# A change to a kernel

A Trainium2 kernel in Tile for eight cores. Each change is traced through the code before it is run; then its result is given, and at the end why.

## The inputs

From the reference program:

~~~python
kernel_name = 'mk_prb_d1_jaxref_r2_24aaca'
_drawn_inputs = setup_float32
def setup_float32(seed: int=0):
    np.random.seed(seed)
    _w = jnp.asarray
    def _L0_attn_setup():
        import jax, jax.numpy as jnp
        import numpy as np
        EMB = 512
        HEADS = 16
        HEAD_DIM = EMB // HEADS
        key = jax.random.key(0)
        ks = jax.random.split(key, 5)
        B, N = (2, 1024)
        x = jax.random.normal(ks[0], (B, N, EMB), dtype=jnp.float32)
        lim_qkv = 1.0 / np.sqrt(EMB)
        qkv_w = jax.random.uniform(ks[1], (3 * EMB, EMB), minval=-lim_qkv, maxval=lim_qkv, dtype=jnp.float32)
        qkv_b = jax.random.uniform(ks[2], (3 * EMB,), minval=-lim_qkv, maxval=lim_qkv, dtype=jnp.float32)
        proj_w = jax.random.uniform(ks[3], (EMB, EMB), minval=-lim_qkv, maxval=lim_qkv, dtype=jnp.float32)
        proj_b = jax.random.uniform(ks[4], (EMB,), minval=-lim_qkv, maxval=lim_qkv, dtype=jnp.float32)
        return {'x': x, 'qkv_w': qkv_w, 'qkv_b': qkv_b, 'proj_w': proj_w, 'proj_b': proj_b}
    _L0_attn_in = _L0_attn_setup()
    def _L0_ffn_setup():
        import jax, jax.numpy as jnp
        import numpy as np
        TOP_K = 2
        key = jax.random.key(0)
        ks = jax.random.split(key, 6)
        B, S, D, E = (8, 2048, 512, 8)
        s = 1.0 / np.sqrt(D)
        return {'x': jax.random.normal(ks[0], (B, S, D), dtype=jnp.float32), 'Wr': jax.random.normal(ks[1], (D, E), dtype=jnp.float32) * s, 'br': jnp.zeros((E,), dtype=jnp.float32), 'W1': jax.random.normal(ks[2], (E, D, D), dtype=jnp.float32) * s, 'b1': jnp.zeros((E, D), dtype=jnp.float32), 'W2': jax.random.normal(ks[3], (E, D, D), dtype=jnp.float32) * s, 'b2': jnp.zeros((E, D), dtype=jnp.float32)}
    _L0_ffn_in = _L0_ffn_setup()
    _d = {'L0_attn_x': _L0_attn_in['x'], 'L0_attn_qkv_w': _L0_attn_in['qkv_w'], 'L0_attn_qkv_b': _L0_attn_in['qkv_b'], 'L0_attn_proj_w': _L0_attn_in['proj_w'], 'L0_attn_proj_b': _L0_attn_in['proj_b'], 'L0_ffn_Wr': _L0_ffn_in['Wr'], 'L0_ffn_br': _L0_ffn_in['br'], 'L0_ffn_W1': _L0_ffn_in['W1'], 'L0_ffn_b1': _L0_ffn_in['b1'], 'L0_ffn_W2': _L0_ffn_in['W2'], 'L0_ffn_b2': _L0_ffn_in['b2']}
    _x0 = _d['L0_attn_x']
    _d['L0_attn_x'] = jax.random.normal(jax.random.fold_in(jax.random.key(0), 1), (4, 2048, 512), dtype=_x0.dtype)
    del _x0
    return _d
def setup_float32(seed=0):
    import zlib
    import numpy as np
    out = dict(_drawn_inputs(seed))
    spreads = {'L0_ffn_br': (0.0, 0.1), 'L0_ffn_b1': (0.0, 0.1), 'L0_ffn_b2': (0.0, 0.1)}
    factors = {'L0_attn_qkv_w': 3.531, 'L0_attn_qkv_b': 4.175, 'L0_attn_proj_b': 3.037}
    for name, (base, spread) in spreads.items():
        noise = np.random.default_rng([zlib.crc32(name.encode()), seed]).standard_normal(out[name].shape)
        drawn = base * np.exp(spread * noise) if base else spread * noise
        out[name] = jnp.asarray(drawn.astype(out[name].dtype))
    for name, factor in factors.items():
        out[name] = (out[name] * factor).astype(out[name].dtype)
    return out
def setup_inputs():
    return {k: jnp.asarray(v).astype(jnp.bfloat16) for k, v in setup_float32(0).items()}
~~~

## The kernel

This version passes the check below.

~~~python
import concourse.bass as bass
import concourse.tile as tile
from contextlib import ExitStack
from concourse import masks, mybir
F32 = mybir.dt.float32
BF16 = mybir.dt.bfloat16
I32 = mybir.dt.int32
U32 = mybir.dt.uint32
AF = mybir.ActivationFunctionType
ALU = mybir.AluOpType
AX = mybir.AxisListType
ACT = mybir.EngineType.Activation
PE = mybir.EngineType.PE
DVE = mybir.EngineType.DVE
PSUM = bass.MemoryType.PSUM
D = 512
OWN = 1024
QC = 256
EPS = 1e-5
SCALE = 32 ** -0.5
GAMMA = 70.0
def input_shard_spec():
    return {"L0_attn_x": (("core_a", "core_b"), None, None)}
def kernel(tc: tile.TileContext, ins: dict, outs: list) -> None:
    nc = tc.nc
    ins = {k: v[tuple(slice(None) for _ in v.shape)] for k, v in ins.items()}
    x = ins["L0_attn_x"]
    qkv_w, qkv_b = ins["L0_attn_qkv_w"], ins["L0_attn_qkv_b"]
    proj_w, proj_b = ins["L0_attn_proj_w"], ins["L0_attn_proj_b"]
    Wr, br = ins["L0_ffn_Wr"], ins["L0_ffn_br"]
    W1, b1 = ins["L0_ffn_W1"], ins["L0_ffn_b1"]
    W2, b2 = ins["L0_ffn_W2"], ins["L0_ffn_b2"]
    out = outs[0][:, :, :].flatten_outer_dims()
    pid = nc.sync.partition_id()
    half = pid % 2
    base_own = nc.sync.snap(half * OWN)
    base_oth = nc.sync.snap(OWN - half * OWN)
    with ExitStack() as st:
        st.enter_context(tc.manual_schedule(engines={PE, ACT, DVE}))
        const = st.enter_context(tc.tile_pool(name="const", bufs=1))
        work = st.enter_context(tc.tile_pool(name="work", bufs=2))
        lnp = st.enter_context(tc.tile_pool(name="lnp", bufs=3))
        pp = st.enter_context(tc.tile_pool(name="pp", bufs=4))
        pap = st.enter_context(tc.tile_pool(name="pap", bufs=4))
        shp = st.enter_context(tc.tile_pool(name="shp", bufs=1))
        qp = st.enter_context(tc.tile_pool(name="qp", bufs=6))
        xt = [const.tile([128, 2, D], BF16, name=f"x{i}") for i in range(4)]
        xt += [shp.tile([128, 2, D], BF16, name=f"x{i}", offset=16 * 1024 + (i - 4) * 2048) for i in range(4, 8)]
        def load_x(eng, i, bases):
            src = x[0, bass.ds(bases[i // 4] + (i % 4) * 256, 256), :]
            eng.dma_start(out=xt[i][:], in_=src.rearrange("(t p) d -> p t d", p=128))
        qw_v = qkv_w.rearrange("(b p) d -> p b d", p=128)
        wraw = shp.tile([128, 12, D], BF16, name="wraw", offset=0)
        praw = shp.tile([128, 4, D], BF16, name="praw", offset=12 * 1024)
        bases = [base_own, base_oth]
        nc.scalar.dma_start(out=wraw[:, 4, :], in_=qw_v[:, 4, :])
        for i in range(8):
            load_x(nc.sync, i, bases)
        epst = const.tile([128, 1], F32, name="epst")
        nc.gpsimd.memset(epst[:], EPS)
        warm = const.tile([128, 1], F32, name="warm")
        nc.scalar.activation(warm[:], epst[:], AF.Sqrt)
        ident = const.tile([128, 128], BF16, name="ident")
        masks.make_identity(nc, ident[:])
        qb = const.tile([128, 12], BF16, name="qb")
        nc.scalar.dma_start(out=qb[:], in_=qkv_b.rearrange("(b p) -> p b", p=128))
        nc.scalar.dma_start(out=wraw[:, 0, :], in_=qw_v[:, 0, :])
        for b in (8, 9):
            nc.scalar.dma_start(out=wraw[:, b, :], in_=qw_v[:, b, :])
        bvb = const.tile([128, D], BF16, name="bvb")
        nc.scalar.dma_start(out=bvb[:], in_=qkv_b[1024:1536].unsqueeze(0).broadcast_to([128, D]))
        x0r = const.tile([1, D], BF16, name="x0r")
        nc.sync.dma_start(out=x0r[:], in_=x[0, 0:1, :])
        x0c = const.tile([128, 4], BF16, name="x0c")
        nc.sync.dma_start(out=x0c[:], in_=x[0, 0, :].rearrange("(k p) -> p k", p=128))
        wr = const.tile([128, 4, 8], BF16, name="wr")
        nc.sync.dma_start(out=wr[:], in_=Wr.rearrange("(k p) e -> p k e", p=128))
        brr = const.tile([1, 8], BF16, name="brr")
        nc.sync.dma_start(out=brr[:], in_=br.unsqueeze(0))
        for g in range(1, 4):
            for part in range(3):
                if part < 2 or g > 1:
                    nc.sync.dma_start(out=wraw[:, part * 4 + g, :], in_=qw_v[:, part * 4 + g, :])
        nc.sync.dma_start(out=praw[:], in_=proj_w.rearrange("(b p) d -> p b d", p=128))
        onesb = const.tile([128, 128], BF16, name="onesb")
        nc.gpsimd.memset(onesb[:], 1.0)
        halves = const.tile([128, 32], BF16, name="halves")
        nc.gpsimd.memset(halves[:], 0.5)
        selr = const.tile([128, 128], BF16, name="selr")
        nc.gpsimd.memset(selr[:], 0.0)
        blk = const.tile([128, 128], BF16, name="blk")
        nc.gpsimd.memset(blk[:], 0.0)
        for j in range(4):
            nc.gpsimd.memset(selr[32 * j:32 * j + 1, :], 1.0)
            nc.gpsimd.memset(blk[32 * j:32 * j + 32, 32 * j:32 * j + 32], 1.0)
        sel3 = const.tile([3, 128], BF16, name="sel3")
        nc.gpsimd.memset(sel3[:], 1.0)
        nc.gpsimd.memset(sel3[0:1, :], 2.0)
        qbf = const.tile([128, 8], F32, name="qbf")
        xnT = [const.tile([128, 4, 256], BF16, name=f"xnT{i}") for i in range(8)]
        xn, mvs, sds = {}, {}, {}
        def ln_stats(i):
            st6 = lnp.tile([128, 2, 6], F32, name="st6")
            mvs[i] = lnp.tile([128, 2, 2], F32, name="mv")
            sds[i] = lnp.tile([128, 2], F32, name="sd")
            for t in range(2):
                nc.vector.bn_stats(st6[:, t, :], xt[i][:, t, :])
                nc.vector.bn_aggr(mvs[i][:, t, :], st6[:, t, :])
        def ln_sqrt(i):
            nc.scalar.activation(sds[i][:], mvs[i][:, :, 1], AF.Sqrt, bias=epst[:])
        def ln_apply(i):
            rs = lnp.tile([128, 2], F32, name="rs")
            nm = lnp.tile([128, 2], F32, name="nm")
            nc.vector.reciprocal(rs[:], sds[i][:])
            nc.vector.scalar_tensor_tensor(nm[:], mvs[i][:, :, 0], -1.0, rs[:], op0=ALU.mult, op1=ALU.mult)
            xn[i] = lnp.tile([128, 2, D], BF16, name="xn")
            nc.gpsimd.tensor_scalar(xn[i][:, 0, :], xt[i][:, 0, :], rs[:, 0:1], nm[:, 0:1], op0=ALU.mult, op1=ALU.add)
            nc.gpsimd.tensor_scalar(xn[i][:, 1, :], xt[i][:, 1, :], rs[:, 1:2], nm[:, 1:2], op0=ALU.mult, op1=ALU.add)
        def transpose_pair(ps, i):
            for t in range(2):
                for k in range(4):
                    nc.tensor.transpose(ps[:, k, t * 128:t * 128 + 128], xn[i][:, t, k * 128:k * 128 + 128], ident[:])
            yield
            nc.scalar.copy(xnT[i][:], ps)
        wT = const.tile([128, 12, 4, 128], BF16, name="wT")
        pT = const.tile([128, 4, D], BF16, name="pT")
        def w_transpose(ps, blks, cp):
            ps = ps.rearrange("p (j k c) -> p j k c", j=2, k=4)
            for j, b in enumerate(blks):
                for k in range(4):
                    nc.tensor.transpose(ps[:, j, k, :], wraw[:, b, k * 128:k * 128 + 128], ident[:])
            yield
            for j, b in enumerate(blks):
                cp(wT[:, b], ps[:, j])
        def p_transpose(ps, k0):
            ps = ps.rearrange("p (k c) -> p k c", k=2)
            for k in range(2):
                for b in range(4):
                    nc.tensor.transpose(ps[:, k, b * 128:b * 128 + 128], praw[:, b, (k0 + k) * 128:(k0 + k) * 128 + 128], ident[:])
            yield
            nc.vector.tensor_copy(pT[:, k0:k0 + 2, :], ps)
        QT, CR, sqq = {}, {}, {}
        KT = [[const.tile([128, 512], BF16, name=f"KT{g}_{i}") for i in range(4)] for g in range(4)]
        V = [[const.tile([128, 2, 256], BF16, name=f"V{g}_{i}") for i in range(8)] for g in range(2)]
        kmx = [const.tile([128, 8], F32, name=f"kmx{g}") for g in range(4)]
        k2 = [const.tile([128, 1], F32, name=f"k2_{g}") for g in range(4)]
        sqk = {}
        def q_proj(ps, c, g):
            for k in range(4):
                nc.tensor.matmul(ps, wT[:, g, k, :], xnT[c][:, k, :], start=k == 0, stop=k == 3)
            yield
            QT[c, g] = qp.tile([128, QC], BF16, name="QT")
            nc.vector.tensor_scalar(QT[c, g][:], ps, qbf[:, g:g + 1], None, op0=ALU.add)
            sqq[c, g] = work.tile([128, QC], BF16, name="sqq")
            nc.gpsimd.tensor_tensor(sqq[c, g][:], QT[c, g][:], QT[c, g][:], op=ALU.mult)
        def q_shift(ps, c, g):
            nc.tensor.matmul(ps, blk[:], sqq[c, g][:], start=True, stop=True)
            yield
            b = work.tile([128, QC], F32, name="qn")
            nc.vector.tensor_scalar(b[:], ps, k2[g][:], None, op0=ALU.mult)
            nc.vector.tensor_scalar(b[:].bitcast(I32), b[:].bitcast(I32), 1, None, op0=ALU.logical_shift_right)
            nc.vector.tensor_scalar(b[:].bitcast(I32), b[:].bitcast(I32), float(0x1FC00100), None, op0=ALU.add)
            CR[c, g] = qp.tile([128, QC], BF16, name="CR")
            nc.vector.tensor_scalar(CR[c, g][:], b[:], -1.01 / SCALE, GAMMA / SCALE, op0=ALU.mult, op1=ALU.add)
        def k_proj(ps, g, i, on_act=False):
            for k in range(4):
                nc.tensor.matmul(ps, wT[:, 4 + g, k, :], xnT[i][:, k, :], start=k == 0, stop=k == 3)
            yield
            dst = KT[g][i // 2][:, (i % 2) * 256:(i % 2) * 256 + 256]
            if on_act:
                nc.scalar.activation(dst, ps, AF.Identity, bias=qbf[:, 4 + g:5 + g])
            else:
                nc.vector.tensor_scalar(dst, ps, qbf[:, 4 + g:5 + g], None, op0=ALU.add)
            if not on_act:
                k_sq(g, i)
        def k_sq(g, i):
            dst = KT[g][i // 2][:, (i % 2) * 256:(i % 2) * 256 + 256]
            sqk[g, i] = work.tile([128, 256], BF16, name="sqk", bufs=4)
            nc.gpsimd.tensor_tensor(sqk[g, i][:], dst, dst, op=ALU.mult)
        def k_norm(ps, g, i):
            nc.tensor.matmul(ps, blk[:], sqk[g, i][:], start=True, stop=True)
            yield
            nc.vector.tensor_reduce(kmx[g][:, i:i + 1], ps, op=ALU.max, axis=AX.X)
            if i == 7:
                k_max(g)
        def k_max(g):
            nc.vector.tensor_reduce(k2[g][:], kmx[g][:], op=ALU.max, axis=AX.X)
            nc.vector.tensor_scalar(k2[g][:], k2[g][:], SCALE * SCALE, None, op0=ALU.mult)
        def v_proj(ps, gp, i, on_act=False):
            ps = ps.rearrange("p (t c) -> p t c", t=2)
            w = wT[:, 8 + 2 * gp:10 + 2 * gp].rearrange("p g k c -> p k g c")
            for t in range(2):
                for k in range(4):
                    nc.tensor.matmul(ps[:, t, :].rearrange("p (g c) -> p g c", g=2), xnT[i][:, k, t * 128:t * 128 + 128], w[:, k],
                                     start=k == 0, stop=k == 3)
            yield
            if on_act:
                nc.scalar.copy(V[gp][i][:], ps)
                nc.gpsimd.tensor_tensor(V[gp][i][:], V[gp][i][:], bvb[:, gp * 256:gp * 256 + 256].unsqueeze(1).broadcast_to([128, 2, 256]),
                                        op=ALU.add)
                return
            nc.vector.tensor_tensor(V[gp][i][:], ps, bvb[:, gp * 256:gp * 256 + 256].unsqueeze(1).broadcast_to([128, 2, 256]),
                                    op=ALU.add)
        def routing(ps):
            st6 = const.tile([1, 6], F32, name="r_st")
            mv = const.tile([1, 2], F32, name="r_mv")
            rs = const.tile([1, 1], F32, name="r_rs")
            nc.vector.bn_stats(st6[:], x0r[:])
            nc.vector.bn_aggr(mv[:], st6[:])
            nc.scalar.activation(rs[:], mv[:, 1:2], AF.Sqrt, bias=epst[0:1, :])
            nc.vector.reciprocal(rs[:], rs[:])
            for k in range(4):
                nc.tensor.matmul(ps[0:1, 0:8], x0c[:, k:k + 1], wr[:, k, :], start=k == 0, stop=k == 3)
            for k in range(4):
                nc.tensor.matmul(ps[0:1, 8:16], onesb[:, 0:1], wr[:, k, :], start=k == 0, stop=k == 3)
            yield
            d = const.tile([1, 16], F32, name="r_d")
            nc.vector.tensor_copy(d[:], ps[0:1, 0:16])
            t1 = const.tile([1, 8], F32, name="r_t1")
            nc.vector.tensor_scalar(t1[:], d[:, 8:16], mv[:, 0:1], None, op0=ALU.mult)
            nc.vector.tensor_tensor(t1[:], d[:, 0:8], t1[:], op=ALU.subtract)
            nc.vector.tensor_scalar(t1[:], t1[:], rs[:], None, op0=ALU.mult)
            sc = const.tile([1, 8], F32, name="r_sc")
            nc.vector.tensor_tensor(sc[:], t1[:], brr[:], op=ALU.add)
            mx = const.tile([1, 8], F32, name="r_mx")
            ix = const.tile([1, 8], U32, name="r_ix")
            nc.vector.max(mx[:], sc[:])
            nc.vector.max_index(ix[:], mx[:], sc[:])
            load_experts(ix)
        w1t = [const.tile([128, 4, D], BF16, name=f"w1_{e}") for e in range(2)]
        w2t = [const.tile([128, 4, D], BF16, name=f"w2_{e}") for e in range(2)]
        b1t = [const.tile([128, 4], BF16, name=f"b1_{e}") for e in range(2)]
        b1f = [const.tile([128, 4], F32, name=f"b1f_{e}") for e in range(2)]
        brow = const.tile([3, D], BF16, name="brow")
        def load_experts(ix):
            nc.sync.dma_start(out=brow[0:1, :], in_=proj_b.unsqueeze(0))
            rr = [nc.sync.value_load(ix[0:1, e:e + 1], min_val=0, max_val=7) for e in range(2)]
            for e in range(2):
                nc.sync.dma_start(out=w1t[e][:], in_=W1[bass.ds(rr[e], 1), :, :].rearrange("o (k p) f -> p (o k) f", p=128))
                nc.sync.dma_start(out=b1t[e][:], in_=b1[bass.ds(rr[e], 1), :].rearrange("o (k p) -> p (o k)", p=128))
            for e in range(2):
                nc.sync.dma_start(out=w2t[e][:], in_=W2[bass.ds(rr[e], 1), :, :].rearrange("o (k p) f -> p (o k) f", p=128))
                nc.sync.dma_start(out=brow[1 + e:2 + e, :], in_=b2[bass.ds(rr[e], 1), :])
        HT = [const.tile([128, 2, 2, 4, 128], BF16, name=f"HT{c}") for c in range(4)]
        def ffn1(ps, e, h2, c):
            ps = ps.rearrange("p (h t q) -> p h t q", h=2, t=2)
            if h2 == 0 and c == 0:
                nc.vector.tensor_copy(b1f[e][:], b1t[e][:])
            for h in range(2):
                hb = 2 * h2 + h
                for k in range(4):
                    nc.tensor.matmul(ps[:, h].rearrange("p t q -> p (t q)"), w1t[e][:, k, hb * 128:hb * 128 + 128], xnT[c][:, k, :],
                                     start=k == 0, stop=k == 3)
            yield
            for h in range(2):
                hb = 2 * h2 + h
                nc.vector.tensor_scalar(HT[c][:, :, e, hb, :], ps[:, h], b1f[e][:, hb:hb + 1], None, op0=ALU.add)
        def gelu(c):
            sl = HT[c][:].rearrange("p a b c d -> p (a b c d)")
            nc.scalar.activation(sl, sl, AF.Gelu)
        def res(c, t):
            return HT[c][:, t].rearrange("p a b c -> p (a b c)").bitcast(F32)
        def ffn2(ps, c, t, part):
            if part == 0:
                nc.tensor.matmul(ps, sel3[:], brow[:], start=True, stop=False)
            for k in range(4):
                nc.tensor.matmul(ps, HT[c][:, t, part, k, :], w2t[part][:, k, :], start=False, stop=part == 1 and k == 3)
            yield
            if part == 1:
                nc.vector.scalar_tensor_tensor(res(c, t), ps, 0.5, xt[c][:, t, :], op0=ALU.mult, op1=ALU.add)
        OT = [const.tile([128, 4, QC], BF16, name=f"OT{c}") for c in range(4)]
        T2 = const.tile([128, QC], F32, name="T2")
        nc.gpsimd.memset(T2[:], 0.0)
        Pt, PA, S = {}, {}, {}
        def qk(n, c, g, i):
            S[n] = [psS.tile([128, 2, 512], F32, name="S") for _ in range(2)]
            for j in range(4):
                sl = slice(32 * j, 32 * j + 32)
                nc.tensor.matmul(S[n][j // 2][:, j % 2, :].rearrange("p (b q) -> p b q", b=2), selr[sl, :],
                                 CR[c, g][sl, :].unsqueeze(1).broadcast_to([32, 2, QC]),
                                 start=True, stop=False, skip_group_check=True)
            for kb in range(2):
                for j in range(4):
                    sl = slice(32 * j, 32 * j + 32)
                    o = (i % 2) * 256 + kb * 128
                    nc.tensor.matmul(S[n][j // 2][:, j % 2, kb * 256:kb * 256 + 256], KT[g][i // 2][sl, o:o + 128],
                                     QT[c, g][sl, :], start=False, stop=True, skip_group_check=True)
        def expo(n):
            Pt[n] = pp.tile([128, 4, 2, QC], BF16, name="P")
            for h in range(2):
                nc.scalar.activation(Pt[n][:, 2 * h:2 * h + 2].rearrange("p j b q -> p j (b q)"), S[n][h][:], AF.Exp, scale=SCALE)
        def padd(n):
            PA[n] = pap.tile([128, 4, QC], BF16, name="PA")
            nc.vector.tensor_tensor(PA[n][:], Pt[n][:, :, 0, :], Pt[n][:, :, 1, :], op=ALU.add)
        def av(n, g, i, acc):
            for kb in range(2):
                for j in range(4):
                    nc.tensor.matmul(acc[32 * j:32 * j + 32, 0:256], V[g // 2][i][:, kb, (g % 2) * 128 + 32 * j:(g % 2) * 128 + 32 * j + 32],
                                     Pt[n][:, j, kb, :], start=i == 0 and kb == 0, stop=i == 7 and kb == 1, skip_group_check=True)
        def sums(n, i, acc):
            for j in range(4):
                nc.tensor.matmul(acc[32 * j:32 * j + 32, 256:512], halves[:], PA[n][:, j, :],
                                 start=False, stop=i == 7, skip_group_check=True)
        def attn_end(c, g, acc, last=False):
            asb = work.tile([128, 2, QC], F32, name="asb")
            rec = work.tile([128, QC], F32, name="rec")
            nc.vector.tensor_scalar(asb[:, 1, :], acc[:, 256:512], 1e-36, None, op0=ALU.max)
            nc.vector.tensor_copy(asb[:, 0, :], acc[:, 0:256])
            for h in range(2):
                sl = slice(h * 128, h * 128 + 128)
                nc.vector.reciprocal(rec[:, sl], asb[:, 1, sl])
                (nc.vector if last else nc.gpsimd).tensor_tensor(OT[c][:, g, sl], asb[:, 0, sl], rec[:, sl], op=ALU.mult)
            nc.gpsimd.tensor_tensor(T2[:], T2[:], rec[:], op=ALU.add)
        mine = {}
        def proj(ps, c, t):
            if t == 0:
                mine[c] = work.tile([128, 2, D], BF16, name="mine")
            for k in range(4):
                nc.tensor.matmul(ps, OT[c][:, k, t * 128:t * 128 + 128], pT[:, k, :], start=k == 0, stop=k == 3)
            yield
            nc.vector.scalar_tensor_tensor(mine[c][:, t, :], ps, 0.5, res(c, t), op0=ALU.mult, op1=ALU.add)
        def emit_out(c):
            ev = shp.tile([128, 8, 2 * D], BF16, name=f"ev{c}", offset=(c % 2) * 16 * 1024)
            with tc.collective(replica_groups=[list(range(8))], shared_outs=[ev[:]], sems=1) as cc:
                (recv,) = cc.sems
                inc = cc.remote_dma_broadcast_einops(ev[:], mine[c][:].rearrange("p t d -> p (t d)"), remote_sem=recv,
                                                     repeat="R p f -> S p R f")
                cc.wait_inc(recv, inc, acquire=[ev[:]])
            for r in range(8):
                dst = out[r * OWN + c * 256:r * OWN + c * 256 + 256, :].rearrange("(t p) d -> p t d", p=128)
                nc.sync.dma_start(out=dst, in_=ev[:, r, :].rearrange("p (t d) -> p t d", t=2))
        NV = 8
        with tc.tile_pool(name="ps0", bufs=1, space=PSUM) as ps0:
            def run(*gens):
                for gen in gens:
                    next(gen)
                for gen in gens:
                    next(gen, None)
            def tl(name, shape=(128, 256), dt=F32, bufs=1):
                return ps0.tile(list(shape), dt, name=name, bufs=bufs)[:]
            run(w_transpose(tl("w", [128, 1024], BF16), [4], nc.scalar.copy))
            for i in range(13):
                if i < 8:
                    ln_stats(i)
                if 1 <= i < 9:
                    ln_apply(i - 1)
                if 4 <= i < 12:
                    k_sq(0, i - 4)
                if 5 <= i:
                    run(k_norm(tl("N", bufs=1), 0, i - 5))
                if 2 <= i < 10:
                    run(transpose_pair(tl("x", [128, 4, 256], BF16, 2), i - 2))
                if 3 <= i < 11:
                    run(k_proj(tl("K", bufs=2), 0, i - 3, on_act=True))
                if i < 8:
                    ln_sqrt(i)
                if i == 1:
                    nc.vector.tensor_copy(qbf[:], qb[:, 0:8])
                    run(w_transpose(tl("w", [128, 1024], BF16), [0, 8], nc.scalar.copy))
                if i == 3:
                    run(q_proj(tl("N", bufs=1), 0, 0))
                if i == 4:
                    run(w_transpose(tl("w", [128, 1024], BF16), [9], nc.scalar.copy))
                if i == 9:
                    rt = routing(tl("R", [1, 512]))
                    next(rt)
                    nc.scalar.activation(warm[:], epst[:], AF.Exp)
                if 5 <= i and i - 5 < NV:
                    run(v_proj(tl("V", [128, 512]), 0, i - 5, on_act=True))
            run(q_shift(tl("N", bufs=1), 0, 0))
            next(rt, None)
        psS = st.enter_context(tc.tile_pool(name="psS", bufs=3, space=PSUM, reuse_waits="tile"))
        psB = st.enter_context(tc.tile_pool(name="psB", bufs=1, space=PSUM, reuse_waits="tile"))
        bank = [psB.tile([128, 512], F32, name=f"bk{i}") for i in range(2)]
        work_q = []
        def add(due, cost, half, fn, *a):
            work_q.append((due, cost, half, fn, a))
        def h_w(bk, blks):
            return w_transpose(bk.bitcast(BF16), blks, nc.vector.tensor_copy)
        def h_p(bk, k0):
            return p_transpose(bk.bitcast(BF16), k0)
        f1 = [(e, h2, c) for e in range(2) for h2 in range(2) for c in range(4)]
        def add_q(c, g):
            add(g * 4 + c, 530, True, q_proj, c, g)
            add(g * 4 + c, 130, True, q_shift, c, g)
        for i in range(NV, 8):
            add(0, 1050, False, v_proj, 0, i)
        for g in range(3):
            add_q(1, g)
            add(4 * g + 2, 530, False, h_w, (4 + g + 1, g + 1))
            add_q(2, g)
            add_q(3, g)
            fill = []
            if g == 0:
                fill += [(260, False, h_w, (10, 11))]
            if g < 2:
                fill += [(1050, False, v_proj, 1, i) for i in range(4 * g, 4 * g + 4)]
            n1 = (5, 6, 5)[g]
            fill += [(1050, False, ffn1) + t for t in f1[:n1]]
            f1 = f1[n1:]
            if g == 2:
                fill += [(530, False, h_p, 0), (530, False, h_p, 2)]
            seq = []
            for i in range(9):
                if i >= 1:
                    seq.append((130, True, k_norm, g + 1, i - 1))
                if i < 8:
                    seq.append((530, True, k_proj, g + 1, i))
            due = 4 * g + 4 if g < 2 else 10
            fill = [(4 * g + 4 if f[2] is not ffn1 else due, *f) for f in fill]
            seq = [(4 * g + 4, *f) for f in seq]
            while seq or fill:
                m = 2 if len(seq) % 2 == 0 else 1
                for w in seq[:m] + fill[:1]:
                    add(*w)
                seq, fill = seq[m:], fill[1:]
            add_q(0, g + 1)
        for c in range(1, 4):
            add_q(c, 3)
        N = 128
        order = [(c, g, i) for g in range(4) for c in range(4) for i in range(8)]
        acc_of = lambda n: bank[(n // 8) % 2]
        qk(0, *order[0])
        credit, CT = 0, 700
        work_q.sort(key=lambda w: w[0])
        issued = {}
        pend = []
        def run_items(n, force=False):
            bk = bank[(n // 8 + (n % 8 > 1)) % 2]
            gens, h, total = [], 0, 0
            while h < 2:
                for w in work_q:
                    due, cost, half, fn, a = w
                    if pend and a != pend[0]:
                        continue
                    if fn in (k_norm, q_shift) and issued.get(a, -9) > n - 2:
                        continue
                    if fn is ffn2 and not pend and n % 8 == 1 and not force:
                        continue
                    break
                else:
                    break
                if h and (half is not True or total + cost > 700):
                    break
                work_q.remove(w)
                if fn is ffn2:
                    pend[:] = [(a[0], a[1], 1)] if a[2] == 0 else []
                if half is None:
                    fn(*a)
                    continue
                gen = fn(bk[:, h * 256:h * 256 + 256] if half else bk[:], *a)
                next(gen)
                gens.append(gen)
                if fn in (k_proj, q_proj):
                    issued[a] = n
                total += cost
                h += 1 if half else 2
            for gen in gens:
                next(gen, None)
            return total
        for n in range(N + 4):
            u, i = n // 8, n % 8
            if n == 80:
                for c in range(4):
                    gelu(c)
                for c in range(4):
                    for t in range(2):
                        for part in range(2):
                            add(12 + c, 1050 + 260 * (part == 0), False, ffn2, c, t, part)
                work_q.sort(key=lambda w: w[0])
            if n < N:
                expo(n)
            if 1 <= n <= N:
                padd(n - 1)
            if n % 2 == 0 and n >= 2:
                for m in (n - 2, n - 1):
                    if m < N:
                        av(m, order[m][1], order[m][2], acc_of(m))
                for m in (n - 3, n - 2):
                    if 0 <= m < N:
                        sums(m, order[m][2], acc_of(m))
                        if order[m][2] == 7:
                            c, g, _ = order[m]
                            attn_end(c, g, acc_of(m), last=m == N - 1)
                            if g == 3 and c < 3:
                                work_q[0:0] = [(0, 1050, False, proj, (c, 0)), (0, 1050, False, proj, (c, 1)), (0, 0, None, emit_out, (c,))]
            if n < N:
                left, pace = 0, 0
                for w in work_q:
                    left += w[1]
                    if w[0] > u:
                        pace = max(pace, left / max(1, (w[0] - u) * 8 - i))
                credit = min(credit + pace, 2500)
                if work_q and i != 2 and (credit > (0 if i % 2 else CT) or work_q[0][0] <= u):
                    credit -= run_items(n)
                if i == 7:
                    while work_q and work_q[0][0] <= u + 1:
                        print("forced", u, work_q[0][3].__name__)
                        issued.clear()
                        credit -= run_items(n, True)
            if n + 1 < N:
                qk(n + 1, *order[n + 1])
        while work_q:
            issued.clear()
            run_items(N - 1, True)
        for t in range(2):
            for _ in proj(bank[t][:], 3, t):
                pass
        emit_out(3)
~~~

## The check

Each version is built for the chip and then run in the instruction-level simulator with its race detector on. The run must end, and the outputs must be finite and agree with the reference within bounds. A version can fail by a data race, a semaphore race, a deadlock, NaN or inf, wrong values, a read of memory that it has not written, or a refusal by the build. The simulator fills memory that was never written with NaN and refuses most reads of bytes that still belong to an earlier tile. Tile gives a tile its slot at its first write; tiles of one tag take their slots in the order in which the code first writes them, while other ready work may be reordered; a deadlock over slots is found when the kernel is built. The race detector takes semaphore waits and drains, with what follows from them, as order. Queue order serves between TensorE's matmuls and transposes, except in the row-tile case below; on another engine it does not order a compute instruction's write after an earlier compute instruction's read, whatever the distance. It also counts as data races, when nothing orders them, two engines on one PSUM bank and 32-partition quadrant, reads included; two matmuls from different row tiles of one tiling mode into one bank and quadrant; and two Pool instructions in which different Q7 cores both read or both write the same 16 partitions, the cores being counted from each operand's start partition. A wait on an engine's compute instruction covers its earlier compute instructions. Most reads of SBUF or PSUM bytes last written under another tensor's name are refused, padding included.

## Change 1, to the kernel above

~~~diff
--- before.py
+++ after.py
@@ -35,6 +35,7 @@
     half = pid % 2
     base_own = nc.sync.snap(half * OWN)
     base_oth = nc.sync.snap(OWN - half * OWN)
+    partner = nc.s_assert_within(nc.sync.snap(pid + 1 - half * 2), 0, 7)
     with ExitStack() as st:
         st.enter_context(tc.manual_schedule(engines={PE, ACT, DVE}))
         const = st.enter_context(tc.tile_pool(name="const", bufs=1))
@@ -140,8 +141,9 @@
             yield
             nc.vector.tensor_copy(pT[:, k0:k0 + 2, :], ps)
         QT, CR, sqq = {}, {}, {}
-        KT = [[const.tile([128, 512], BF16, name=f"KT{g}_{i}") for i in range(4)] for g in range(4)]
-        V = [[const.tile([128, 2, 256], BF16, name=f"V{g}_{i}") for i in range(8)] for g in range(2)]
+        KW = 1028
+        KT = [const.tile([128, 2, KW], BF16, name=f"KT{g}") for g in range(4)]
+        V = [const.tile([128, 2, 4, 2, 256], BF16, name=f"V{g}") for g in range(2)]
         kmx = [const.tile([128, 8], F32, name=f"kmx{g}") for g in range(4)]
         k2 = [const.tile([128, 1], F32, name=f"k2_{g}") for g in range(4)]
         sqk = {}
@@ -152,7 +154,7 @@
             QT[c, g] = qp.tile([128, QC], BF16, name="QT")
             nc.vector.tensor_scalar(QT[c, g][:], ps, qbf[:, g:g + 1], None, op0=ALU.add)
             sqq[c, g] = work.tile([128, QC], BF16, name="sqq")
-            nc.gpsimd.tensor_tensor(sqq[c, g][:], QT[c, g][:], QT[c, g][:], op=ALU.mult)
+            nc.vector.tensor_tensor(sqq[c, g][:], QT[c, g][:], QT[c, g][:], op=ALU.mult)
         def q_shift(ps, c, g):
             nc.tensor.matmul(ps, blk[:], sqq[c, g][:], start=True, stop=True)
             yield
@@ -166,25 +168,42 @@
             for k in range(4):
                 nc.tensor.matmul(ps, wT[:, 4 + g, k, :], xnT[i][:, k, :], start=k == 0, stop=k == 3)
             yield
-            dst = KT[g][i // 2][:, (i % 2) * 256:(i % 2) * 256 + 256]
+            dst = KT[g][:, i // 4, (i % 4) * 256:(i % 4) * 256 + 256]
             if on_act:
                 nc.scalar.activation(dst, ps, AF.Identity, bias=qbf[:, 4 + g:5 + g])
             else:
                 nc.vector.tensor_scalar(dst, ps, qbf[:, 4 + g:5 + g], None, op0=ALU.add)
             if not on_act:
-                k_sq(g, i)
-        def k_sq(g, i):
-            dst = KT[g][i // 2][:, (i % 2) * 256:(i % 2) * 256 + 256]
+                k_sq(g, i, nc.vector)
+        def k_sq(g, i, eng):
+            dst = KT[g][:, i // 4, (i % 4) * 256:(i % 4) * 256 + 256]
             sqk[g, i] = work.tile([128, 256], BF16, name="sqk", bufs=4)
-            nc.gpsimd.tensor_tensor(sqk[g, i][:], dst, dst, op=ALU.mult)
+            eng.tensor_tensor(sqk[g, i][:], dst, dst, op=ALU.mult)
         def k_norm(ps, g, i):
             nc.tensor.matmul(ps, blk[:], sqk[g, i][:], start=True, stop=True)
             yield
             nc.vector.tensor_reduce(kmx[g][:, i:i + 1], ps, op=ALU.max, axis=AX.X)
-            if i == 7:
-                k_max(g)
+            if g == 0 and i == 7:
+                nc.vector.tensor_reduce(k2[g][:], kmx[g][:], op=ALU.max, axis=AX.X)
+                nc.vector.tensor_scalar(k2[g][:], k2[g][:], SCALE * SCALE, None, op0=ALU.mult)
+            if g > 0 and i == 3:
+                nc.vector.tensor_reduce(kf(g, 0), kmx[g][:, 0:4], op=ALU.max, axis=AX.X)
+        def kf(g, h):
+            return KT[g][:, h, 1024:1026].bitcast(F32)
+        def gather(src, name, n):
+            buf = shp.tile([128, 8, n], BF16, name=name, offset=16 * 1024)
+            with tc.collective(replica_groups=[list(range(8))], shared_outs=[buf[:]], sems=1) as cc:
+                (recv,) = cc.sems
+                inc = cc.remote_dma_broadcast_einops(buf[:], src, remote_sem=recv, repeat="R p f -> S p R f")
+                cc.wait_inc(recv, inc, acquire=[buf[:]])
+            return buf[:, bass.ds(partner, 1), :].rearrange("p o f -> p (o f)")
+        def k_share(g):
+            nc.sync.dma_start(out=KT[g][:, 1, :], in_=gather(KT[g][:, 0, :], f"kb{g}", KW))
+        def v_share(r):
+            f = lambda h: V[1][:, h, 2 * r:2 * r + 2].rearrange("p a b c -> p (a b c)")
+            nc.sync.dma_start(out=f(1), in_=gather(f(0), f"vb{r}", 1024))
         def k_max(g):
-            nc.vector.tensor_reduce(k2[g][:], kmx[g][:], op=ALU.max, axis=AX.X)
+            nc.vector.tensor_tensor(k2[g][:], kf(g, 0), kf(g, 1), op=ALU.max)
             nc.vector.tensor_scalar(k2[g][:], k2[g][:], SCALE * SCALE, None, op0=ALU.mult)
         def v_proj(ps, gp, i, on_act=False):
             ps = ps.rearrange("p (t c) -> p t c", t=2)
@@ -195,11 +214,11 @@
                                      start=k == 0, stop=k == 3)
             yield
             if on_act:
-                nc.scalar.copy(V[gp][i][:], ps)
-                nc.gpsimd.tensor_tensor(V[gp][i][:], V[gp][i][:], bvb[:, gp * 256:gp * 256 + 256].unsqueeze(1).broadcast_to([128, 2, 256]),
+                nc.scalar.copy(V[gp][:, i // 4, i % 4], ps)
+                nc.gpsimd.tensor_tensor(V[gp][:, i // 4, i % 4], V[gp][:, i // 4, i % 4], bvb[:, gp * 256:gp * 256 + 256].unsqueeze(1).broadcast_to([128, 2, 256]),
                                         op=ALU.add)
                 return
-            nc.vector.tensor_tensor(V[gp][i][:], ps, bvb[:, gp * 256:gp * 256 + 256].unsqueeze(1).broadcast_to([128, 2, 256]),
+            nc.vector.tensor_tensor(V[gp][:, i // 4, i % 4], ps, bvb[:, gp * 256:gp * 256 + 256].unsqueeze(1).broadcast_to([128, 2, 256]),
                                     op=ALU.add)
         def routing(ps):
             st6 = const.tile([1, 6], F32, name="r_st")
@@ -282,8 +301,8 @@
             for kb in range(2):
                 for j in range(4):
                     sl = slice(32 * j, 32 * j + 32)
-                    o = (i % 2) * 256 + kb * 128
-                    nc.tensor.matmul(S[n][j // 2][:, j % 2, kb * 256:kb * 256 + 256], KT[g][i // 2][sl, o:o + 128],
+                    o = (i % 4) * 256 + kb * 128
+                    nc.tensor.matmul(S[n][j // 2][:, j % 2, kb * 256:kb * 256 + 256], KT[g][sl, i // 4, o:o + 128],
                                      QT[c, g][sl, :], start=False, stop=True, skip_group_check=True)
         def expo(n):
             Pt[n] = pp.tile([128, 4, 2, QC], BF16, name="P")
@@ -295,7 +314,7 @@
         def av(n, g, i, acc):
             for kb in range(2):
                 for j in range(4):
-                    nc.tensor.matmul(acc[32 * j:32 * j + 32, 0:256], V[g // 2][i][:, kb, (g % 2) * 128 + 32 * j:(g % 2) * 128 + 32 * j + 32],
+                    nc.tensor.matmul(acc[32 * j:32 * j + 32, 0:256], V[g // 2][:, i // 4, i % 4, kb, (g % 2) * 128 + 32 * j:(g % 2) * 128 + 32 * j + 32],
                                      Pt[n][:, j, kb, :], start=i == 0 and kb == 0, stop=i == 7 and kb == 1, skip_group_check=True)
         def sums(n, i, acc):
             for j in range(4):
@@ -345,7 +364,7 @@
                 if 1 <= i < 9:
                     ln_apply(i - 1)
                 if 4 <= i < 12:
-                    k_sq(0, i - 4)
+                    k_sq(0, i - 4, nc.gpsimd)
                 if 5 <= i:
                     run(k_norm(tl("N", bufs=1), 0, i - 5))
                 if 2 <= i < 10:
@@ -387,33 +406,26 @@
             add(0, 1050, False, v_proj, 0, i)
         for g in range(3):
             add_q(1, g)
-            add(4 * g + 2, 530, False, h_w, (4 + g + 1, g + 1))
-            add_q(2, g)
-            add_q(3, g)
-            fill = []
+            ks = 4 * g + 2
+            add(ks, 530, False, h_w, (4 + g + 1, g + 1))
+            fill = [(1050, False, ffn1) + t for t in f1[:8]]
+            f1 = f1[8:]
             if g == 0:
-                fill += [(260, False, h_w, (10, 11))]
-            if g < 2:
-                fill += [(1050, False, v_proj, 1, i) for i in range(4 * g, 4 * g + 4)]
-            n1 = (5, 6, 5)[g]
-            fill += [(1050, False, ffn1) + t for t in f1[:n1]]
-            f1 = f1[n1:]
+                fill[0:0] = [(260, False, h_w, (10, 11))] + [(1050, False, v_proj, 1, i) for i in range(4)]
             if g == 2:
                 fill += [(530, False, h_p, 0), (530, False, h_p, 2)]
-            seq = []
-            for i in range(9):
-                if i >= 1:
-                    seq.append((130, True, k_norm, g + 1, i - 1))
-                if i < 8:
-                    seq.append((530, True, k_proj, g + 1, i))
-            due = 4 * g + 4 if g < 2 else 10
-            fill = [(4 * g + 4 if f[2] is not ffn1 else due, *f) for f in fill]
-            seq = [(4 * g + 4, *f) for f in seq]
-            while seq or fill:
-                m = 2 if len(seq) % 2 == 0 else 1
-                for w in seq[:m] + fill[:1]:
-                    add(*w)
-                seq, fill = seq[m:], fill[1:]
+            for i in range(4):
+                add(ks, 530, True, k_proj, g + 1, i)
+            add_q(2, g)
+            for i in range(4):
+                add(ks, 130, True, k_norm, g + 1, i)
+            add(ks, 0, None, k_share, g + 1)
+            add_q(3, g)
+            for j, w in enumerate(fill):
+                add(4 * g + 4, *w)
+                if g == 0 and j in (2, 4):
+                    add(4 * g + 4, 0, None, v_share, j // 2 - 1)
+            add(4 * g + 4, 0, None, k_max, g + 1)
             add_q(0, g + 1)
         for c in range(1, 4):
             add_q(c, 3)
@@ -423,44 +435,55 @@
         qk(0, *order[0])
         credit, CT = 0, 700
         work_q.sort(key=lambda w: w[0])
-        issued = {}
-        pend = []
+        issued, pend = {}, []
+        def ready(n, w, force):
+            due, cost, half, fn, a = w
+            if pend:
+                return fn is ffn2 and a == pend[0]
+            if fn is ffn2:
+                return a[2] == 0 and (force or n % 8 != 1)
+            if fn is k_norm:
+                return (k_proj, a) in issued and (force or issued[k_proj, a] < n)
+            if fn is q_shift:
+                return (q_proj, a) in issued and (a[1] == 0 or (k_max, (a[1],)) in issued) and (force or issued[q_proj, a] < n)
+            if fn is k_share:
+                return all((k_norm, (a[0], i)) in issued for i in range(4))
+            if fn is v_share:
+                return all((v_proj, (1, 2 * a[0] + i)) in issued for i in range(2))
+            if fn is k_max:
+                return (k_share, a) in issued and (force or issued[k_share, a] < n - 9)
+            return True
         def run_items(n, force=False):
             bk = bank[(n // 8 + (n % 8 > 1)) % 2]
-            gens, h, total = [], 0, 0
+            gens, h, total, now = [], 0, 0, []
             while h < 2:
-                for w in work_q:
-                    due, cost, half, fn, a = w
-                    if pend and a != pend[0]:
-                        continue
-                    if fn in (k_norm, q_shift) and issued.get(a, -9) > n - 2:
-                        continue
-                    if fn is ffn2 and not pend and n % 8 == 1 and not force:
-                        continue
+                w = next((w for w in work_q if ready(n, w, force)), None)
+                if w is None:
                     break
-                else:
-                    break
-                if h and (half is not True or total + cost > 700):
+                due, cost, half, fn, a = w
+                if h and (half is not True or total + cost > 1100):
                     break
                 work_q.remove(w)
+                if half is None:
+                    fn(*a)
+                    issued[fn, a] = n
+                    continue
                 if fn is ffn2:
                     pend[:] = [(a[0], a[1], 1)] if a[2] == 0 else []
-                if half is None:
-                    fn(*a)
-                    continue
                 gen = fn(bk[:, h * 256:h * 256 + 256] if half else bk[:], *a)
                 next(gen)
                 gens.append(gen)
-                if fn in (k_proj, q_proj):
-                    issued[a] = n
+                now.append((fn, a))
                 total += cost
                 h += 1 if half else 2
             for gen in gens:
                 next(gen, None)
+            for f in now:
+                issued[f] = n
             return total
         for n in range(N + 4):
             u, i = n // 8, n % 8
-            if n == 80:
+            if n == 64:
                 for c in range(4):
                     gelu(c)
                 for c in range(4):
@@ -496,12 +519,10 @@
                 if i == 7:
                     while work_q and work_q[0][0] <= u + 1:
                         print("forced", u, work_q[0][3].__name__)
-                        issued.clear()
                         credit -= run_items(n, True)
             if n + 1 < N:
                 qk(n + 1, *order[n + 1])
         while work_q:
-            issued.clear()
             run_items(N - 1, True)
         for t in range(2):
             for _ in proj(bank[t][:], 3, t):
~~~

### Trace

1. The hunks, in order.
 - `partner`: a sync register value.
 - `KT[g]` becomes [128, 2, 1028] and `V[g]` becomes [128, 2, 4, 2, 256]; block i moves to half i//4.
 - `sqq` (tag in `work`, bufs=2) moves from gpsimd to DVE. `k_sq` takes an engine.
 - `k_norm` writes `kf(g, 0)` for g>0. `gather`, `k_share` and `v_share` are new and use tiles `kb{g}`/`vb{r}` in `shp` at 16 KiB. `k_max` is moved.
 - `qk`, `av` and `v_proj` get new indices.
 - The queue is rebuilt, `ready` is new, the pair limit goes from 700 to 1100, `gelu` moves to n=64, and both `issued.clear()` calls go.

2. `partner`: `pid + 1 - half * 2` gives 0→1, 1→0, 6→7, 7→6, all inside 0..7. The load order `bases[i // 4] + (i % 4) * 256` makes block 4+j the partner's own block j. The gather copies the partner's half 0 into half 1 unpermuted, so K and V indices agree. This closes.

3. `kf(g, h)` starts at byte 2048 or 2056+2048=4104, both multiples of 4, which satisfies the Trainium skill's SBUF alignment rule. `v_share(r)` takes blocks 2r and 2r+1, 1024 contiguous elements. These shapes fit.

4. Space: `KT` grows from 16384 to 16448 bytes. `kb` ends at 16384+8·1028·2=32832, so `shp` grows by 64. The growth is small. `kb`/`vb` overlap `xt[4..7]` and `ev1`, and reuse goes through the collective's `shared_outs`, the same form that `ev2` uses over `ev0`.

5. Does `k_share` send bytes nobody wrote? `gather(KT[g][:, 0, :], ...)` covers columns 0..1027. `k_proj` writes 0..1023 and `kf(g, 0)` writes 1024..1025. Columns 1026 and 1027 have no writer, so the DMA carries never-written bytes. No arithmetic reads them. This stays open as a possible run-time fault.

6. `sqq` has two slots. Each `q_proj` writes one, and only `q_shift` frees it. The new `ready` holds `q_shift` for g>0 until `(k_max, (g,))` is issued, and `k_max` waits for `issued[k_share, a] < n - 9`; `q_proj` is always ready. Can three `q_proj` be issued ahead of a held `q_shift`? The queue has to be run by hand.

7. First stretch. At n=0 the due-4 cumulative is 18670, so pace is 583. The pairs `k_proj` 0,1 and 2,3 go at n=5 and 6, `k_share(1)` at n=11. The eight `ffn1` go at n=19 to 29. At n=31 `k_max(1)`, `q_proj(0,1)` and `q_proj(1,1)` go together (1060 ≤ 1100), and the forced pass issues both shifts. Two slots are held at most: no fault here.

8. Middle stretch. From n=32, 13550 remains due by 8. `k_share(2)` goes at n=44, and the last of the eight `ffn1` at n=61, before `gelu` at n=64. At n=63 `k_max(2)` is ready (44 < 54), `q_proj(0,2)` and `q_proj(1,2)` go as a pair, and both shifts are forced. Credit ends near -600. Two slots again.

9. Third stretch. At n=64 the sixteen `ffn2` items join, with cumulative 27070 due by 15, so pace is about 483 (27070/56). Issue by step:
 - n=65 `h_w`; n=67 and 69 the `k_proj` pairs.
 - n=71 `q_proj(2,2)` with `k_norm` 0; n=72 has credit about 527, below 700, and issues nothing.
 - n=73 `q_shift(2,2)` with `k_norm` 1; n=74 is skipped (i=2); n=75 `k_norm` 2 and 3.
 - n=76 `k_share(3)` and `q_proj(3,2)`; n=77 `q_shift(3,2)`; n=78 and 79 the two `h_p`.

 `k_max(3)` therefore becomes ready only at n=86. The forced test at n=79 finds head due 12 > 10.

10. n=80, credit near 2496: `k_max(3)` is not ready, so `q_proj(0,3)` is taken. `q_shift(0,3)` is not ready, the next is a full-bank `ffn2`, and the loop breaks. `sqq(0,3)` takes slot one.

11. n=81, i=1: `pend` is empty, and `ffn2` part 0 is refused by `n % 8 != 1`. The first ready item is `q_proj(1,3)`. With h=1 the next ready is `q_proj(2,3)`, since `q_shift(1,3)` is held and `ffn2` is refused. 530+530=1060 passes the 1100 limit. `sqq(1,3)` takes slot two; `sqq(2,3)` needs the slot of `sqq(0,3)`.

12. Does that wait resolve? `sqq(2,3)` is now a DVE write, and DVE and PE are both in `manual_schedule`, so their order is the code's. The write waits for the `q_shift(0,3)` matmul, emitted at n=86 or later. Before it on PE stands, at n=82, `sums(81, ...)`, which reads `PA[81]` from `padd(81)`, a DVE instruction behind the blocked `sqq(2,3)`. DVE waits for PE and PE for DVE. With gpsimd writing `sqq`, as before, DVE would not itself have stood on that slot.

13. How sensitive is the count? `q_proj(0,3)` one step earlier would leave `ffn2` pending at n=81 and avoid the triple. The tightest gate is n=72, short by about 170 of credit, and the paces there are plain divisions. The finding holds with a modest margin.

14. Ranking. The slot cycle is fixed by the emitted order, independent of data or timing, and is found while the kernel is built. The unwritten columns 1026..1027 could only show later, in the run. The forecast is a deadlock over the two `sqq` slots around n=81.

Verdict before the run: it deadlocks (chance of passing: 14 in 100).

### Result

The version deadlocked.

~~~text
concourse.bass_interp.DeadlockException: Deadlock detected!
Tile sqq_3930 (needed by I-3931, InstTensorTensor from kernel.py::157) is waiting for a slot of tag 'sqq' (without tag= or offset=, a tile's tag is its name) of pool 'work' (bufs=2); all of that tag's slots are held by sqq_3895, sqq_3926.
If the tiles on a line above must be live at the same time, raise bufs= for their tag or give some of them another tag.
Core 0, ins I-3950, InstTensorTensor from kernel.py::313 deadlocked waiting for instruction I-3931, InstTensorTensor from kernel.py::157 to start in instruction I-3950
Core 0, ins I-3973, InstTensorScalarPtr from kernel.py::326 deadlocked waiting for instruction I-3950, InstTensorTensor from kernel.py::313 to start in instruction I-3973
Core 0, ins I-3974, InstTensorCopy from kernel.py::327 deadlocked waiting for instruction I-3973, InstTensorScalarPtr from kernel.py::326 to start in instruction I-3974
Core 0, ins I-3975, InstReciprocal from kernel.py::330 deadlocked waiting for instruction I-3973, InstTensorScalarPtr from kernel.py::326 to complete in instruction I-3975
Core 0, ins I-3975, InstReciprocal from kernel.py::330 deadlocked waiting for instruction I-3974, InstTensorCopy from kernel.py::327 to start in instruction I-3975
Core 0, ins I-3976, InstTensorTensor from kernel.py::331 deadlocked waiting for instruction I-3975, InstReciprocal from kernel.py::330 to complete in instruction I-3976
Core 0, ins I-3976, InstTensorTensor from kernel.py::331 deadlocked waiting for instruction I-3974, InstTensorCopy from kernel.py::327 to complete in instruction I-3976
Core 0, ins I-3977, InstReciprocal from kernel.py::330 deadlocked waiting for instruction I-3973, InstTensorScalarPtr from kernel.py::326 to complete in instruction I-3977
Core 0, ins I-3977, InstReciprocal from kernel.py::330 deadlocked waiting for instruction I-3975, InstReciprocal from kernel.py::330 to start in instruction I-3977
Core 0, ins I-3978, InstTensorTensor from kernels/tile_
~~~

## Trying a fix

Steps 10 to 12 found this: I-3931, `sqq`'s DVE write for `sqq_3930`, waits on `sqq_3895` and `sqq_3926` with bufs=2, and I-3950 queues behind it. Four slots cover one group. The columns of step 5 and a possible split `ffn2` pair are mended too.

~~~diff
--- before.py
+++ after.py
@@ -144,4 +144,6 @@
         KW = 1028
         KT = [const.tile([128, 2, KW], BF16, name=f"KT{g}") for g in range(4)]
+        for g in range(1, 4):
+            nc.gpsimd.memset(KT[g][:, 0, 1026:KW], 0.0)
         V = [const.tile([128, 2, 4, 2, 256], BF16, name=f"V{g}") for g in range(2)]
         kmx = [const.tile([128, 8], F32, name=f"kmx{g}") for g in range(4)]
@@ -154,5 +156,5 @@
             QT[c, g] = qp.tile([128, QC], BF16, name="QT")
             nc.vector.tensor_scalar(QT[c, g][:], ps, qbf[:, g:g + 1], None, op0=ALU.add)
-            sqq[c, g] = work.tile([128, QC], BF16, name="sqq")
+            sqq[c, g] = work.tile([128, QC], BF16, name="sqq", bufs=4)
             nc.vector.tensor_tensor(sqq[c, g][:], QT[c, g][:], QT[c, g][:], op=ALU.mult)
         def q_shift(ps, c, g):
@@ -515,5 +517,5 @@
                         pace = max(pace, left / max(1, (w[0] - u) * 8 - i))
                 credit = min(credit + pace, 2500)
-                if work_q and i != 2 and (credit > (0 if i % 2 else CT) or work_q[0][0] <= u):
+                if work_q and i != 2 and (pend or credit > (0 if i % 2 else CT) or work_q[0][0] <= u):
                     credit -= run_items(n)
                 if i == 7:
~~~

The held group 3 shifts need three slots, and four are given for 1024 more bytes per partition; the counted total stays below 208 KiB. The memset defines all sent columns. Serving `pend` at the next step keeps both `ffn2` parts in one bank across the switch at n % 8 == 2. The six `QT` slots just suffice in unit 10. The gathers with the register slice have not yet run, so they carry the main risk. Chance of passing: 66 in 100.

The patched version passed the check.

The run confirms that the three hunks together pass the check, gathers included (not run on a chip). The patch cures the slot ring for the check, gives up 1024 bytes per partition and undoes no part of the change. "The memset defines all sent columns" is too wide: it writes only 1026 and 1027. "The six `QT` slots just suffice in unit 10" is off by one: only the tiles of (2,2), (3,2), (0,3), (1,3) and (2,3) are live at once there, so one slot is spare. The memset and `pend` hunks are not proven alone. A limit on `q_proj` in `ready` that also counts `now` is another place to mend.

## Why change 1 failed

A slot of `sqq` comes back only after the `q_shift` matmul that reads the tile, and in `manual_schedule` neither DVE nor PE can run later work past a blocked instruction. So where PE must wait, before the first held reader, for DVE work behind the blocked write, the tiles written before that reader and still unread may not outnumber the slots. This follows from `ready`, the pair limit and the build's slot rule. The printed messages show the slot and the DVE work behind it; the wait of PE for DVE that closes the ring is read from the code. Before the change the limit was 700, `q_shift` had no `k_max` gate, and gpsimd wrote the square.

On a chip. The build stops while the instructions are being ordered, so no program exists and nothing reaches a chip.

The trace in hindsight. The forecast was right, by the true cause; steps 10 to 12 decided it. The ids agree: 31 from `sqq_3895` to `sqq_3926` is one TensorTensor, `qk` with two tiles and twelve matmuls, `expo`, `padd`, eight projection matmuls, then a QT tile and its add.

Step 12 is false in "at n=82, `sums(81, ...)`": n=82 issues `sums` for 79 and 80, and `sums(81)` comes at n=84, still before n=86, so the ring stands. Step 6 is false in "`q_proj` is always ready": not while `pend` is set. Step 13 is false in "The tightest gate is n=72": by the same divisions n=24 falls short of 700 by about 11 and n=48 by about 23, so the margin was thinner than stated, though the run took the traced path.

Step 5's unwritten columns are real in the failing version. The patched version keeps `KW = 1028` and writes them with a memset; whether they alone would fail was not run.

To carry over. When a change delays the reader of a pooled tile and lets writers pair up, count the tiles written before the first delayed read and still unread against `bufs`, and check whether the writer's engine has a fixed order that the reader depends on.
